# A change to a kernel

A Trainium2 kernel in raw Bass. Each change is traced through the code before it is run; then its result is given, and at the end why.

## The inputs

From the reference program:

~~~python
kernel_name = 'mk_adaln_d1_jaxref_r8_41a9a2'
_drawn_inputs = setup_inputs
def setup_inputs(seed: int=0):
    np.random.seed(seed)
    _w = jnp.asarray
    def _L0_attn_setup():
        import jax, jax.numpy as jnp
        import numpy as np
        NUM_HEADS = 16
        key = jax.random.key(seed)
        k1, k2, k3 = jax.random.split(key, 3)
        B, S, H = (2, 256, 256)
        x = jax.random.normal(k1, (B, S, H), dtype=jnp.float32)
        lim_qkv = (6.0 / (H + 3 * H)) ** 0.5
        lim_out = (6.0 / (H + H)) ** 0.5
        Wqkv = jax.random.uniform(k2, (3 * H, H), jnp.float32, -lim_qkv, lim_qkv)
        bqkv = jnp.zeros((3 * H,), jnp.float32)
        Wout = jax.random.uniform(k3, (H, H), jnp.float32, -lim_out, lim_out)
        bout = jnp.zeros((H,), jnp.float32)
        return {'x': x, 'Wqkv': Wqkv, 'bqkv': bqkv, 'Wout': Wout, 'bout': bout}
    _L0_attn_in = _L0_attn_setup()
    def _L0_ffn_setup():
        import jax, jax.numpy as jnp
        import numpy as np
        E, H, I = (8, 256, 512)
        TOP_K = 1
        B, S = (1, 256)
        key = jax.random.key(seed)
        ks = jax.random.split(key, 7)
        std = 0.02
        return {'hidden_states': jax.random.normal(ks[0], (B, S, H), dtype=jnp.float32), 'router_w': jax.random.normal(ks[1], (E, H), dtype=jnp.float32) * std, 'gate_up_proj': jax.random.normal(ks[2], (E, H, 2 * I), dtype=jnp.float32) * std, 'down_proj': jax.random.normal(ks[3], (E, I, H), dtype=jnp.float32) * std, 'shared_gate_w': jax.random.normal(ks[4], (H, I), dtype=jnp.float32) * std, 'shared_up_w': jax.random.normal(ks[5], (H, I), dtype=jnp.float32) * std, 'shared_down_w': jax.random.normal(ks[6], (I, H), dtype=jnp.float32) * std}
    _L0_ffn_in = _L0_ffn_setup()
    _L0_c = _w((lambda *s: np.random.randn(*s).astype(np.float32) * 0.05)(4, 256))
    _L0_wmod = _w((lambda *s: np.random.randn(*s).astype(np.float32) * 0.05)(256, 6 * 256) * 256 ** (-0.5))
    _d = {'L0_attn_x': _L0_attn_in['x'], 'L0_attn_Wqkv': _L0_attn_in['Wqkv'], 'L0_attn_bqkv': _L0_attn_in['bqkv'], 'L0_attn_Wout': _L0_attn_in['Wout'], 'L0_attn_bout': _L0_attn_in['bout'], 'L0_ffn_router_w': _L0_ffn_in['router_w'], 'L0_ffn_gate_up_proj': _L0_ffn_in['gate_up_proj'], 'L0_ffn_down_proj': _L0_ffn_in['down_proj'], 'L0_ffn_shared_gate_w': _L0_ffn_in['shared_gate_w'], 'L0_ffn_shared_up_w': _L0_ffn_in['shared_up_w'], 'L0_ffn_shared_down_w': _L0_ffn_in['shared_down_w'], 'L0_c': _L0_c, 'L0_wmod': _L0_wmod}
    _x0 = _d['L0_attn_x']
    _d['L0_attn_x'] = jax.random.normal(jax.random.fold_in(jax.random.key(seed), 1), (4, 512, 256), dtype=_x0.dtype)
    del _x0
    return _d
def setup_inputs(seed=0):
    import zlib
    import numpy as np
    out = dict(_drawn_inputs(seed))
    spreads = {'L0_attn_bqkv': (0.0, 0.309), 'L0_attn_bout': (0.0, 0.332)}
    factors = {'L0_ffn_router_w': 8.0,
     'L0_ffn_gate_up_proj': 8.0,
     'L0_ffn_down_proj': 8.0,
     'L0_ffn_shared_gate_w': 8.0,
     'L0_ffn_shared_up_w': 8.0,
     'L0_ffn_shared_down_w': 8.0}
    for name, (base, spread) in spreads.items():
        noise = np.random.default_rng([zlib.crc32(name.encode()), seed]).standard_normal(out[name].shape)
        drawn = base * np.exp(spread * noise) if base else spread * noise
        out[name] = jnp.asarray(drawn.astype(out[name].dtype))
    for name, factor in factors.items():
        out[name] = (out[name] * factor).astype(out[name].dtype)
    return out
~~~

## The kernel

This version passes the check below. Parts that the changes do not touch are left out, as marked.

~~~python
import numpy as np
import concourse.bass as bass
from concourse import mybir
from contextlib import ExitStack
F32, F16, BF16, I32 = mybir.dt.float32, mybir.dt.float16, mybir.dt.bfloat16, mybir.dt.int32
U32 = mybir.dt.uint32
ALU = mybir.AluOpType
ACT = mybir.ActivationFunctionType
AX = mybir.AxisListType
P = 128
B, S, H = 4, 512, 256
NH, HD = 16, 16
E, I = 8, 512
TT = S // P
# ... lines 15 to 22 left out
ROW = 520
OOB = 1 << 20
NEG = -1e30
UNITS = 11
BU = 4 * UNITS
CUM = [4, 8, 10, 11]
STEP = 1024
GR = 4
YR = 4
NEAR = 3
GAP = 10240
SPLIT_AT = 5
DEEP = 1
POOL_UNITS = (9, 11, 13, 15)
# ... lines 37 to 42 stand in the diff
    return [(0, 0, 4), (1, 0, 2), (1, 2, 2)] + [(t, i, 1) for t in (2, 3) for i in range(4)]
def key_units():
    return [(0, i, 1) for i in range(4)] + [(1, i, 1) for i in range(4)] + [(2, 0, 2), (2, 2, 2), (3, 0, 4)]
SIDE = [(1, "max", 0, 1), (4, "v", 1, 0), (5, "stats1", 2, 0), (6, "v", 1, 1),
        (9, "attn", -1, 0), (10, "norm1", 2, 0), (11, "attn", -1, 1),
        (14, "turn", 2, 0), (16, "turn", 2, 1), (19, "out", -1, 0), (21, "out", -1, 1),
        (22, "stats2", -1, 0), (23, "qk", 2, 0), (25, "scale2", -1, 0), (25, "qk", 2, 1), (26, "max", 1, 0),
        (27, "scale2", -1, 1), (28, "parts2", -1, 0), (29, "scale2", -1, 2), (29, "qk", 2, 2),
        (30, "parts2", -1, 1), (31, "scale2", -1, 3), (31, "qk", 2, 3), (33, "parts2", -1, 2),
        (35, "parts2", -1, 3), (20, "bias", 0, 0), (38, "h2", -1, 0), (40, "h2", -1, 1),
        (42, "route", -1, 0)]
LAST = [(3, "up", 0, 0), (7, "hidden", 0, 0), (8, "up", 0, 1), (12, "hidden", 0, 1), (13, "up", 0, 2),
        (17, "hidden", 0, 2), (18, "up", 0, 3), (24, "hidden", 0, 3), (28, "down", 0, 0),
        (31, "down", 0, 1)]
def side_jobs(b, n):
    early = 6 if b < 0 else 0
    jobs = [(job, b + d, part) for at, job, d, part in SIDE
            if at - (min(early, at - 2) if d == 2 else 0) == n and 0 <= b + d < B]
    if b == B - 1:
        jobs += [(job, c, part) for at, job, c, part in LAST if at == n]
    return jobs
def build(nc, x, wqkvT, bqkv, bqkc, woutT, bout, rwT, gup, down, sgw, suw, sdw, cT, wmod, out):
    ctx = ExitStack()
    with ctx:
        def sb(name, shape, dt=F32):
            return ctx.enter_context(nc.sbuf_tensor(name, shape, dt))
        def sem(name):
            return ctx.enter_context(nc.semaphore(name))
        qk_d = nc.dram_tensor("qk_d", [2, 2, NH, 3, HD, S], F16).ap()
        ng_d = nc.dram_tensor("ng_d", [2, 2, 2, 32, P], F16).ap()
        mod_d = nc.dram_tensor("mod_d", [B, 4 * H], F32).ap()
        gb_d = nc.dram_tensor("gb_d", [B, H], F32).ap()
        xs_d = nc.dram_tensor("xs_d", [RT * P, ROW // 2], U32).ap()
        W = sb("W", [P, (E + 1) * WX + GAP], F16)
        x_sb = sb("x_sb", [P, NT, H])
        row = sb("row", [P, NT, ROW], F16)
        row32 = row[:, :, :].bitcast(F32)
        h2T = sb("h2T", [P, 2, KC, B * S], F16)
        stage = sb("stage", [P, 3, STEP])
        ffn = W[:, NEAR * WX:NEAR * WX + GAP].bitcast(F32)
        probs = W[:, (E + 1) * WX:(E + 1) * WX + GAP].bitcast(F32)
        gbb = sb("gbb", [P, B, H])
        boutb = sb("boutb", [P, H])[:, :]
# ... lines 86 to 93 stand in the diff
        iw_i = sb("iw_i", [P, E], I32)
        ij_i = sb("ij_i", [P, NT], I32)
        it_i = sb("it_i", [P, RT], I32)
        iw = sb("iw", [P, E])
        ij = sb("ij", [P, NT])
        it = sb("it", [P, RT])
        cs = sb("cs", [P, 2, KC, B])
        sac = sb("sac", [P, KC, B])
        cac = sb("cac", [P, KC, B])
        bqk = sb("bqk", [P, 4])
        st1 = sb("st1", [P, NT, 6])
        mv1 = sb("mv1", [P, NT, 2])
        ve1 = sb("ve1", [P, NT])
# ... lines 107 to 112 left out
        rw16 = sb("rw16", [P, 2, KC, E], F16)
        lg = sb("lg", [P, NT, E])
        mx = sb("mx", [P, 2, 2, 32])
        mx_v = mx[:, :, :, :].rearrange("p r f (two i t) -> p r f two i t", two=2, i=4)
        negm = sb("negm", [32, 2, P], F16)
        rec = sb("rec", [P, 2, NH])
# ... lines 119 to 122 left out
        oh16 = sb("oh16", [P, NT, E], F16)
# ... lines 124 to 127 left out
        base = sb("base", [P, E])
# ... lines 129 to 136 left out
        fillb = sb("fillb", [P, ROW], F16)
        fill = fillb[:, :]
        at = [0]
        def early(cols, dt=F32):
            n = cols * (2 if dt == F32 else 1)
            v = W[:, at[0]:at[0] + n]
            at[0] += n
            return v.bitcast(F32) if dt == F32 else v
        wq16 = early(2 * KC * 3 * H, F16).rearrange("p (s k n) -> p s k n", s=2, k=KC)
        xn = early(TT * H).rearrange("p (t n) -> p t n", t=TT)
        h1 = early(2 * KC * S, F16).rearrange("p (s k n) -> p s k n", s=2, k=KC)
        h32 = early(KC * S).rearrange("p (k n) -> p k n", k=KC)
        q32 = h32
        bvb = early(H)
# ... lines 151 to 157 stand in the diff
        OTs = early(2 * S).rearrange("p (r n) -> p r n", r=2)
        an = early(TT * H).rearrange("p (t n) -> p t n", t=TT)
        aT = early(2 * KC * S, F16).rearrange("p (s k n) -> p s k n", s=2, k=KC)
        bc = early(2 * 3 * H).rearrange("p (r n) -> p r n", r=2)
        o1 = early(TT * H).rearrange("p (t n) -> p t n", t=TT)
        h2f = o1
        assert at[0] <= (E + 1) * WX
        pt_at = [0, 4 * 512, 4 * 896, 4 * 1152]
        PT = [probs[:, pt_at[j]:pt_at[j] + 4 * (S - P * j)].rearrange("p (i n) -> p i n", i=4)
              for j in range(TT)]
        wm = stage[:, :, :].rearrange("p a b -> p (a b)").rearrange("p (k n) -> p k n", k=KC)
        hs = h2T[:, :, :, :].rearrange("p a b c -> p (a b c)").bitcast(F32)
        wq_s = hs[:, 0:KC * 3 * H].rearrange("p (k n) -> p k n", k=KC)
# ... lines 171 to 176 left out
        hT = ffn[:, 4 * I:8 * I].bitcast(F16).rearrange("p (s f n) -> p s f n", s=2, f=FC)
        yo = ffn[:, 8 * I:9 * I].rearrange("p (r n) -> p r n", r=2)
        xT = [h2T[:, 0, n, 3 * S:4 * S] for n in range(2)]
        gbr = [h2T[:, n // 2, n % 2, S:2 * S].bitcast(F32) for n in range(GR)]
        ry = [h2T[:, n // 2, n % 2, 2 * S:3 * S].bitcast(F32) for n in range(YR)]
        rhT = hT.rearrange("p s f n -> p (s f n)").rearrange("p (r s f n) -> p r s f n", r=4, s=2, f=FC)[:, 0:2]
        bank = [ctx.enter_context(nc.psum_tensor(f"bank{i}", [P, 512], F32)) for i in range(8)]
        S0, S1, T0, T1, T2, OTb, M0, M1 = bank
        SB = [S0, S1, T2]
        def t_bank(N):
            return [T0, T1][N % 2] if N < BU * (B - 1) else [T0, T1, T2][N % 3]
        s_const = sem("s_const")
        s_c = sem("s_c")
        s_wm = sem("s_wm")
        s_wmr = sem("s_wmr")
        s_wq = sem("s_wq")
        s_wo = sem("s_wo")
        s_bias = sem("s_bias")
        s_x = [sem(f"s_xin{b}") for b in range(B)]
# ... lines 196 to 202 stand in the diff
        s_md = sem("s_md")
        s_bc = [sem(f"s_bc{r}") for r in range(2)]
        s_gbb = sem("s_gbb")
        s_wh = sem("s_wh")
        s_wl = sem("s_wl")
        s_mv = sem("s_mv")
        s_rstd = sem("s_rstd")
        s_xn = sem("s_xn")
        s_xt = sem("s_xt")
        s_h1h = sem("s_h1h")
        s_h32 = sem("s_h32")
        s_h1l = sem("s_h1l")
        s_qkv = sem("s_qkv")
# ... lines 216 to 222 left out
        s_s1 = sem("s_s1")
        s_mx = sem("s_mx")
# ... lines 225 to 227 left out
        s_ng = [[sem(f"s_ng{r}_{f}") for f in range(2)] for r in range(2)]
# ... lines 229 to 261 left out
        s_hid = sem("s_hid")
        s_hh = sem("s_hh")
        s_hl = sem("s_hl")
# ... lines 265 to 311 left out
        def staged(n):
            if slot(n) < 3:
                return stage[:, slot(n), :].rearrange("p (s n) -> p s n", s=4)
            return h2T[:, :, :, 0:S].bitcast(F32).rearrange("p a k n -> p (a k) n")
        def loaded_count(n):
            return 32 * sum(slot(m) == slot(n) for m in range(n + 1))
        def weights(n, part):
            e, u = unit_list[n]
            c = place(e) + STEP * u + part * WE
# ... lines 321 to 324 left out
        def early_splits(b, gr):
            if b == B - 2:
                return range(gr, gr + 1) if gr < 3 else range(0)
            if b == B - 1:
                return range(3 + 2 * gr, 5 + 2 * gr) if gr < 3 else range(0)
# ... lines 330 to 336 left out
        def _(sp):
# ... lines 338 to 346 left out
            sp.dma_start(wo_s, woutT.rearrange("(k p) n -> p k n", p=P)).then_inc(s_wo, 16)
            sp.dma_start(rw_s[:, :, :], rwT.rearrange("(k p) n -> p k n", p=P)).then_inc(s_wo, 16)
            for b in range(1, B):
                sp.dma_start(x_sb[:, TT * b:TT * (b + 1), :],
                             x[b].rearrange("(t p) n -> p t n", p=P)).then_inc(s_x[b], 16)
            def qk_out(b, f):
                r = b % 2
                for a, j, part in ((0, 0, 0), (0, 2, 0), (1, 0, 2), (1, 1, 2), (0, 1, 1), (1, 2, 3)):
                    if (a, j) == (0, 0):
                        sp.wait_ge(s_qh, 4 * b + 2 * (f + 1))
                    if (a, j) == (0, 1):
                        sp.wait_ge(s_ql, 4 * b + 2 * (f + 1))
                    sp.dma_start(qk_d[r, a, 8 * f:8 * f + 8, j], qk16[:, part, f]).then_inc(s_qkw[r][f], 16)
# ... lines 360 to 375 stand in the diff
                r = b % 2
                if b >= 2:
                    sp.wait_ge(s_rl, TT * (b - 1))
                sp.dma_start(bc[:, r, :], mod_d[b, 0:3 * H].partition_broadcast(P)).then_inc(s_bc[r], 16)
            def maxima_out(b, f):
                sp.wait_ge(s_neg, 2 * b + f + 1)
                sp.dma_start(ng_d[b % 2, f].rearrange("s p q -> p s q"), negm[:, :, :]).then_inc(s_ngw, 16)
            def maxima(b, f):
                r = b % 2
# ... lines 385 to 391 stand in the diff
                    sp.wait_ge(s_mp, 1)
                before = [m for m in range(n) if slot(m) == slot(n)]
                if before:
                    sp.wait_ge(*split_done(before[-1]))
                elif n >= 12:
                    sp.wait_ge(s_u, FC)
                dst, s = staged(n), s_eld[slot(n)]
                if e == E and u < 2:
                    dst = dst.rearrange("p s n -> p (s n)")
                    sp.dma_start(dst[:, 0:I], sgw[u * P:(u + 1) * P, :]).then_inc(s, 16)
                    sp.dma_start(dst[:, I:2 * I], suw[u * P:(u + 1) * P, :]).then_inc(s, 16)
                elif e == E:
                    sp.dma_start(dst, sdw.rearrange("(f p) n -> p f n", p=P)).then_inc(s, 32)
                elif u < 2:
                    sp.dma_start(dst, gu_v[e, u].rearrange("p (s n) -> p s n", s=4)).then_inc(s, 32)
                else:
                    sp.dma_start(dst, dn_v[e]).then_inc(s, 32)
            qk_out(0, 0)
            stacks(0, 0)
            qk_out(0, 1)
            stacks(0, 1)
            loaded = 0
            for b in range(-1, B):
                if b >= 0:
                    maxima_out(b, 1)
# ... lines 417 to 423 stand in the diff
                                 ).then_inc(s_fill, 16)
                while loaded < {-1: 0, 0: 3, 1: 3, 2: 6, 3: 12}[b]:
                    expert_load(loaded)
                    loaded += 1
                if b < 0:
                    qk_out(1, 0)
                    stacks(1, 0)
                if b + 1 < B:
                    maxima_out(b + 1, 0)
                    maxima(b + 1, 0)
                if 2 <= b + 2 < B:
                    qk_out(b + 2, 0)
                    stacks(b + 2, 0)
# ... lines 437 to 467 left out
                sp.dma_start(row[:, q, :].bitcast(U32), xs_d[P * r:P * (r + 1), :]).then_inc(s_ld[q], 16)
        @block.gpsimd
        def _(po):
            g = nc.gpsimd
            n_po = [0]
            def link(ins):
                n_po[0] += 1
                ins.then_inc(s_po, 1)
                po.wait_ge(s_po, n_po[0])
            link(g.memset(ident[:, :], 0.0))
            link(g.affine_select(out=ident[:, :], in_=ident[:, :], compare_op=ALU.not_equal, fill=1.0,
                                 base=0, pattern=[[-1, P]], channel_multiplier=1))
            g.tensor_copy(ident16[:, :], ident[:, :])
# ... lines 481 to 496 stand in the diff
                g.memset(onesE[:, :], 1.0)
                link(g.memset(tri16[:, :], 1.0))
                g.affine_select(out=tri16[:, :], in_=tri16[:, :], compare_op=ALU.is_ge, fill=0.0,
                                base=-1, pattern=[[1, P]], channel_multiplier=-1)
                g.iota(iw_i[:, :], pattern=[[-1, E]], base=E, channel_multiplier=0)
                g.iota(ij_i[:, :], pattern=[[P, NT]], base=0, channel_multiplier=0)
                link(g.iota(it_i[:, :], pattern=[[1, RT]], base=0, channel_multiplier=0))
                g.tensor_copy(iw[:, :], iw_i[:, :])
                g.tensor_copy(ij[:, :], ij_i[:, :])
                g.tensor_copy(it[:, :], it_i[:, :])
                g.iota(row32[:, :, 257].bitcast(I32), pattern=[[P, NT]], base=0, channel_multiplier=1)
                g.iota(row32[:, :, 258].bitcast(I32), pattern=[[1, B], [0, TT]], base=0, channel_multiplier=0)
                link(g.memset(row32[:, :, 259], 0.0))
            def rstd(ve, mv, rs, b, ready, done):
                c = slice(TT * b, TT * (b + 1))
                po.wait_ge(ready, b + 1)
                link(g.tensor_scalar(ve[:, c], mv[:, c, 1], EPS, 0.0, ALU.add, ALU.add))
                g.tensor_tensor(rs[:, c], ve[:, c], neghalf[:, :], ALU.pow).then_inc(done, 1)
            def modulation_rows(part):
                if part == 0:
                    po.wait_ge(s_mr, 2)
                    g.tensor_copy(m4[:, H:2 * H], mraw[:, H:2 * H])
                    g.tensor_scalar(m4[:, 2 * H:3 * H], mraw[:, 2 * H:3 * H], 1.0, 0.0, ALU.add, ALU.add)
                gate = slice(3 * H * part, 3 * H * part + H)
                sign, size = m4t[:, 0:H], m4t[:, H:2 * H]
                link(g.tensor_scalar(sign, mraw[:, gate], 0.0, 2.0, ALU.is_ge, ALU.mult))
# ... lines 523 to 526 left out
                if part == 0:
                    link(i)
                else:
                    i.then_inc(s_m4, 1)
                    po.wait_ge(s_m4, 1)
            def h_low(b, k):
                po.wait_ge(s_h32, KC * b + k + 1)
                if b and k == 0:
                    po.wait_ge(s_qkv, 6 * b)
                g.tensor_tensor(h1[:, 1, k], h32[:, k], h1[:, 0, k], ALU.subtract).then_inc(s_h1l, 1)
            def qk_low(b, u):
                po.wait_ge(s_q32, 4 * b + u + 1)
                if b and u % 2 == 0:
                    po.wait_ge(s_qkw[(b - 1) % 2][u // 2], 16 * 6 * ((b - 1) // 2 + 1))
                g.tensor_tensor(qk16[:, 2 * (u % 2) + 1, u // 2], q32[:, u % 2],
                                qk16[:, 2 * (u % 2), u // 2], ALU.subtract).then_inc(s_ql, 1)
            def bias_x(b):
                po.wait_ge(s_bc[b % 2], 16 * (b // 2 + 1))
                po.wait_ge(s_xn, TT * (b + 1))
                if b == 0:
                    po.wait_ge(s_bias, 48)
# ... lines 548 to 551 left out
                g.tensor_copy(ve1[0:1, 0:1], ve1[0:1, 0:1]).then_inc(s_xb, 1)
            def mask(G, j):
                po.wait_ge(s_exp, UNITS * G + CUM[j])
                d = PT[j][:, :, 0:P]
                g.affine_select(out=d, in_=d, compare_op=ALU.is_ge, fill=0.0, base=0,
                                pattern=[[0, 4], [1, P]], channel_multiplier=-1).then_inc(s_msk, 1)
            def modulate2(b, t):
                po.wait_ge(s_hm, TT * b + t + 1 - (2 if b == B - 1 else 0))
                link(g.tensor_tensor(h2f[:, t], h2f[:, t], bc[:, b % 2, 2 * H:3 * H], ALU.mult))
                g.tensor_tensor(h2f[:, t], h2f[:, t], bc[:, b % 2, H:2 * H], ALU.add).then_inc(s_h2, 1)
            def split_low(n):
                po.wait_ge(s_eh, n + 1)
                link(g.tensor_scalar(staged(n), staged(n), WS, 0.0, ALU.mult, ALU.add))
                g.tensor_tensor(weights(n, 1), staged(n), weights(n, 0), ALU.subtract).then_inc(s_elp, 1)
            rstd(ve1, mv1, rs1, 0, s_mv, s_rstd)
# ... lines 567 to 571 left out
            for b in range(-1, B):
                for n in range(BU):
# ... lines 574 to 581 left out
                    for job, c, k in side_jobs(b, n):
                        if job == "stats1":
                            rstd(ve1, mv1, rs1, c, s_mv, s_rstd)
# ... lines 585 to 600 left out
            po.wait_ge(s_pos, 1)
            po.wait_ge(s_srow, 1)
            po.wait_ge(s_fill, 16 * (B - 1))
# ... lines 604 to 606 left out
            def gate_rows(r):
                po.wait_ge(s_ld[r % NT], 16 * (r // NT + 1))
                if r == 0:
                    po.wait_ge(s_u, FC * B)
                if r >= GR:
                    po.wait_ge(s_rye, r - GR + 1)
# ... lines 613 to 617 left out
            po.wait_ge(s_out, 16 * B)
            for r in range(RT):
                po.wait_ge(s_rye, r + 1)
                g.indirect_dma_start(out.rearrange("b s n -> (b s) n"),
                                     bass.IndirectOffsetOnAxis(ap=row32[:, r % NT, 257:258].bitcast(U32), axis=0),
                                     ry[r % YR], None, bounds_check=B * S - 1, oob_is_err=False,
# ... lines 624 to 626 left out
                po.wait_ge(s_add, 16 * (r + 1))
        @block.scalar
        def _(ac):
# ... lines 630 to 638 left out
            def h_parts(b, k):
# ... lines 640 to 645 left out
                for dst, s in ((h1[:, 0, k], s_h1h), (h32[:, k], s_h32)):
                    a.activation(dst, side_bank("turn", b, k)[:, :], ACT.Identity, bias=sac[:, k, b:b + 1],
                                 scale=cac[:, k, b:b + 1]).then_inc(s, 1)
            def qk_parts(b, u):
# ... lines 650 to 657 left out
                for dst, s in ((qk16[:, 2 * isk, u // 2], s_qh), (q32[:, u % 2], s_q32)):
                    a.activation(dst, side_bank("qk", b, u)[:, :], ACT.Identity,
                                 bias=bqk[:, 2 * isk + u // 2:2 * isk + u // 2 + 1],
                                 scale=1.0 / WS if isk else 0.25 / WS).then_inc(s, 1)
            def exps(N):
                G, n = N // UNITS, N % UNITS
                j, i, m = KU[n]
                w = S - P * j
                ac.wait_ge(s_st, N + 1)
                if i == 0 and G:
                    ac.wait_ge(s_pv, 4 * (G - 1) + j + 1)
                a.activation(PT[j][:, i:i + m, :],
                             t_bank(N)[:, 0:m * w].rearrange("p (i n) -> p i n", i=m),
# ... lines 671 to 690 left out
            def h2_high(b):
                ac.wait_ge(s_ht, 2 * b + 1)
                a.activation(h2T[:, 0, :, S * b:S * (b + 1)],
                             side_bank("h2", b, 0)[:, :].bitcast(F16).rearrange("p (k n) -> p k n", k=KC),
# ... lines 695 to 730 left out
            for c, bk in enumerate((T0, T1)):
                a.activation(mraw[:, 512 * c:512 * (c + 1)], bk[0:B, :], ACT.Copy).then_inc(s_mr, 1)
            other_high()
            for b in range(-1, B):
                for n in range(BU):
                    G = NG * b + n // UNITS
# ... lines 737 to 795 left out
        def _(ve):
            v = nc.vector
            n_dv = [0]
            def link(ins):
                n_dv[0] += 1
                ins.then_inc(s_dv, 1)
                ve.wait_ge(s_dv, n_dv[0])
# ... lines 803 to 819 left out
            def v_out(b, k):
                ve.wait_ge(s_qkv, 6 * b + 5 + k)
                if k == 0 and b == 0:
                    ve.wait_ge(s_const, 3)
                if k == 0 and b >= 2:
                    ve.wait_ge(s_pv, 16 * (b - 1))
                for t in (2 * k, 2 * k + 1):
                    dst = v1[b % 2][:, NH * 17 * t:NH * 17 * (t + 1)].rearrange("p (h d) -> p h d", d=17)
                    src = M1[:, H * (t % 2):H * (t % 2 + 1)].rearrange("p (h d) -> p h d", d=HD)
                    v.scalar_tensor_tensor(dst[:, :, 0:HD], src, 1.0 / WS,
                                           bvb.rearrange("p (h d) -> p h d", d=HD),
# ... lines 831 to 834 left out
                v.tensor_copy(sac[:, :, :], T2[:, 0:8].rearrange("p (k b) -> p k b", k=KC))
                v.tensor_scalar(cac[:, :, :], T2[:, 8:16].rearrange("p (k b) -> p k b", k=KC),
                                1.0, None, ALU.add)
                v.tensor_scalar(bqk[:, 0:2], bqk[:, 0:2], 0.25, None, ALU.mult).then_inc(s_col, 1)
            def low_qkv():
                ve.wait_ge(s_wh, 1)
                v.scalar_tensor_tensor(wq16[:, 1], wq_s, WS, wq16[:, 0], ALU.mult,
                                       ALU.subtract).then_inc(s_wl, 1)
            def low_others():
                ve.wait_ge(s_wh, 3)
                v.scalar_tensor_tensor(wo16[:, 1], wo_s, WS, wo16[:, 0], ALU.mult, ALU.subtract)
                v.scalar_tensor_tensor(rw16[:, 1], rw_s[:, :, :], WS, rw16[:, 0], ALU.mult,
                                       ALU.subtract).then_inc(s_wl, 1)
            def maxima(N):
# ... lines 849 to 855 stand in the diff
                v.tensor_reduce(mx_v[:, b % 2, hp0 // 4, par, i:i + m, t],
                                SB[N % 3][:, 0:m * w].rearrange("p (i n) -> p i n", i=m),
                                AX.X, ALU.max).then_inc(s_mx, 1)
            def negate(b, f):
                ve.wait_ge(s_mt, 2 * b + f + 1)
                if b or f:
                    ve.wait_ge(s_ngw, 16 * (2 * b + f))
                link(v.tensor_scalar(negm[:, 0], M1[0:32, 0:P], -1.0, None, ALU.mult))
                v.scalar_tensor_tensor(negm[:, 1], M1[0:32, 0:P], -1.0, negm[:, 0], ALU.mult,
                                       ALU.subtract).then_inc(s_neg, 1)
            def normalise(G):
                b, gr = G // NG, G % NG
                ve.wait_ge(s_rt, G + 1)
                if b and gr == 0:
                    ve.wait_ge(s_at, KC * b)
                src = M0[:, :].rearrange("p (t i d) -> p t i d", t=TT, i=4)
                r = rec[:, G % 2, :].rearrange("p (t i) -> p t i", t=TT)
                link(v.reciprocal(r, src[:, :, :, HD]))
                par, hp0 = group_heads(gr)
                dst = an.rearrange("p t (h two d) -> p two t h d", two=2, d=HD)[:, par, :, hp0:hp0 + 4]
                v.tensor_tensor(dst, src[:, :, :, 0:HD], r.unsqueeze(3).to_broadcast([P, TT, 4, HD]),
# ... lines 877 to 917 left out
            def h2_low(b):
                ve.wait_ge(s_ht, 2 * b + 2)
                v.tensor_copy(h2T[:, 1, :, S * b:S * (b + 1)],
                              side_bank("h2", b, 1)[:, :].bitcast(F16).rearrange("p (k n) -> p k n", k=KC)
# ... lines 922 to 955 left out
            def shared_out(b, half):
                for t in (2 * half, 2 * half + 1):
                    n = TT * b + t
                    if b < DEEP:
                        y = M1[:, H * (t % 2):H * (t % 2 + 1)]
                        ve.wait_ge(s_y, TT * b + 2 * half + 2)
                    else:
                        y = [T0, T1, T2, OTb][t][:, 0:H]
                        ve.wait_ge(s_y, n + 1)
                    if n == 0:
                        ve.wait_ge(s_gbb, 16)
                    if n >= 2:
                        ve.wait_ge(s_x3, n - 1)
                    v.scalar_tensor_tensor(yo[:, n % 2], y, 1.0 / WS, gbb[:, b],
                                           ALU.mult, ALU.mult).then_inc(s_ye, 1)
                for t in (2 * half, 2 * half + 1):
                    add_shared(TT * b + t)
            stats1(0)
# ... lines 974 to 984 stand in the diff
                    if b + 1 < B:
                        maxima(BU * (b + 1) + n)
                    if n % UNITS == 7 and G > 0:
                        normalise(G - 1)
                    if b < 0 and n == 22:
                        low_others()
                    for job, c, k in side_jobs(b, n):
                        if job == "max":
                            negate(c, k)
                        elif job == "v":
                            v_out(c, k)
                        elif job == "stats1":
                            stats1(c)
# ... lines 998 to 1009 left out
                        elif job == "h2" and k == 1:
                            h2_low(c)
                        elif job == "route":
                            logits(c)
                        elif job == "up":
                            hidden(FC * c + k)
                        elif job == "hidden":
                            hidden_low(FC * c + k)
                        elif job == "down":
                            shared_out(c, k)
                    if n % UNITS == (SPLIT_AT if b == B - 1 else 8):
                        for u in early_splits(b, n // UNITS):
                            split_low(u)
# ... lines 1023 to 1029 stand in the diff
                                     ALU.is_equal))
                link(v.tensor_tensor(ohw[:, :, :], oh[:, :, :], iw[:, :].unsqueeze(1).to_broadcast([P, NT, E]),
                                     ALU.mult))
                link(v.tensor_reduce(wtop[:, :], ohw[:, :, :], AX.X, ALU.max))
                link(v.tensor_tensor(oh[:, :, :], ohw[:, :, :], wtop[:, :].unsqueeze(2).to_broadcast([P, NT, E]),
                                     ALU.is_equal))
                v.tensor_copy(oh16[:, :, :], oh[:, :, :]).then_inc(s_oh, 1)
            def slots():
                ve.wait_ge(s_rank, 1)
                count = OTb[:, 0:E]
                rank = T2[:, 0:NT * E].rearrange("p (t e) -> p t e", t=NT)
                link(v.tensor_tensor(cmpc[:, :, :], count.unsqueeze(2).to_broadcast([P, E, NT]),
                                     ij[:, :].unsqueeze(1).to_broadcast([P, E, NT]), ALU.is_gt))
                link(v.tensor_reduce(ntile[:, :], cmpc[:, :, :], AX.X, ALU.add))
                link(v.tensor_tensor_scan(ends[:, :], onesE[:, :], ntile[:, :], 0.0, ALU.mult, ALU.add))
                link(v.tensor_tensor(base[:, :], ends[:, :], ntile[:, :], ALU.subtract))
                link(v.tensor_scalar(base[:, :], base[:, :], float(P), None, ALU.mult))
                link(v.tensor_tensor(posf[:, :, :], rank, base[:, :].unsqueeze(1).to_broadcast([P, NT, E]),
# ... lines 1048 to 1051 left out
                link(v.tensor_tensor(tec[:, :, :], it[:, :].unsqueeze(2).to_broadcast([P, RT, E]),
                                     ends[:, :].unsqueeze(1).to_broadcast([P, RT, E]), ALU.is_ge))
# ... lines 1054 to 1095 left out
            def rows_in(r):
# ... lines 1097 to 1099 left out
                v.tensor_copy(xT[r % 2], T0[:, 0:256].bitcast(F16)).then_inc(s_rxe, 1)
# ... lines 1101 to 1130 left out
        def _(pe):
            t_ = nc.tensor
            def split_mm(outp, pairs, **kw):
                prods = [p for (ah, al, bh, bl) in pairs for p in ((ah, bh), (ah, bl), (al, bh))]
                for n, (l, r) in enumerate(prods):
                    i = t_.matmul(outp, l, r, start=(n == 0), stop=(n == len(prods) - 1), **kw)
                return i
            def modulation_columns():
                pe.wait_ge(s_sc, 1)
                pe.wait_ge(s_wm, 16)
                for c in range(4):
                    for k in range(KC):
                        i = t_.matmul(T2[:, 4 * c:4 * c + 4], wm[:, k, P * c:P * (c + 1)], cs[:, 1, k],
                                      start=(k == 0), stop=(k == KC - 1))
                i.then_inc(s_mc, 1)
            def modulation_rows():
                pe.wait_ge(s_wmr, 16)
                for c, bk in enumerate((T0, T1)):
                    for k in range(KC):
                        i = t_.matmul(bk[0:B, :], cs[:, 1, k], wm[:, k, 512 * (c + 1):512 * (c + 2)],
# ... lines 1151 to 1153 left out
            def take_bank(job, c, k):
                if last_job:
                    pe.wait_ge(*released(*last_job[-1]))
                last_job.append((job, c, k))
            def turn(b, k):
                pe.wait_ge(s_xn, TT * (b + 1))
                for t in range(TT):
                    i = t_.transpose(side_bank("turn", b, k)[:, P * t:P * (t + 1)], xn[:, t, P * k:P * (k + 1)], ident[:, :])
                i.then_inc(s_xt, 1)
            def project_qk(b, u):
                pe.wait_ge(s_wl, 1)
                pe.wait_ge(s_h1l, KC * (b + 1))
                c = H * (u % 2) + P * (u // 2)
                split_mm(side_bank("qk", b, u)[:, :], [(wq16[:, 0, k, c:c + P], wq16[:, 1, k, c:c + P], h1[:, 0, k], h1[:, 1, k])
                                    for k in range(KC)]).then_inc(s_qkv, 1)
            def project_v(b, half):
                for t in (2 * half, 2 * half + 1):
                    sl = slice(P * t, P * (t + 1))
                    i = split_mm(M1[:, H * (t % 2):H * (t % 2 + 1)],
                                 [(h1[:, 0, k, sl], h1[:, 1, k, sl], wq16[:, 0, k, 2 * H:3 * H],
                                   wq16[:, 1, k, 2 * H:3 * H]) for k in range(KC)])
                i.then_inc(s_qkv, 1)
            def scores(N):
# ... lines 1177 to 1183 stand in the diff
                    pe.wait_ge(s_const, 2)
                    pe.wait_ge(s_q32, 4)
                if N == 2:
                    pe.wait_ge(s_col, 1)
                if N >= 3:
                    pe.wait_ge(s_mx, N - 2)
                w = P * (t + 1)
# ... lines 1191 to 1201 stand in the diff
            def scores_t(N):
                b, gr = N // BU, N % BU // UNITS
                j, i0, m = KU[N % UNITS]
                r = b % 2
                par, hp0 = group_heads(gr)
                if N % (BU // 2) == 0:
                    pe.wait_ge(s_ng[r][gr // 2], 16 * 2 * (b // 2 + 1))
                if N == 0:
                    pe.wait_ge(s_mr, 2)
                before = [n for n in range(max(N - 3, 0), N) if t_bank(n) is t_bank(N)]
                if before:
                    pe.wait_ge(s_exp, before[-1] + 1)
                if t_bank(N) is T2:
                    pe.wait_ge(s_mx, BU * B)
# ... lines 1216 to 1223 stand in the diff
                if gr == 0 and j == 0:
                    pe.wait_ge(s_v, TT * (b + 1))
                if j == 0 and G:
                    pe.wait_ge(s_ote, G)
                pe.wait_ge(s_msk, 4 * G + j + 1)
                par, hp0 = group_heads(gr)
                for i in range(4):
                    h = 2 * (hp0 + i) + par
                    c = 17 * (NH * j + h)
                    q = t_.matmul(OTb[32 * i:32 * i + 32, P * j:S], v1[b % 2][:, c:c + 32], PT[j][:, i],
                                  start=(j == 0), stop=(j == TT - 1), tile_position=(0, 32 * i),
                                  skip_group_check=True)
                q.then_inc(s_pv, 1)
            def turn_out(G):
# ... lines 1238 to 1240 left out
                for t in range(TT):
                    q = t_.transpose(M0[:, P * t:P * (t + 1)], OTs[:, G % 2, P * t:P * (t + 1)], ident[:, :])
                q.then_inc(s_rt, 1)
            def attn_turn(b, k):
# ... lines 1245 to 1247 left out
                for t in range(TT):
                    q = t_.transpose(side_bank("attn", b, k)[:, P * t:P * (t + 1)],
                                     an[:, t, P * k:P * (k + 1)], ident[:, :])
                q.then_inc(s_at, 1)
            def output(b, half):
# ... lines 1253 to 1255 left out
                for t in (2 * half, 2 * half + 1):
                    sl = slice(P * t, P * (t + 1))
                    split_mm(side_bank("out", b, half)[:, H * (t % 2):H * (t % 2 + 1)],
                             [(aT[:, 0, k, sl], aT[:, 1, k, sl], wo16[:, 0, k], wo16[:, 1, k])
                              for k in range(KC)]).then_inc(s_o, 1)
            def h2_turn(b, part):
                pe.wait_ge(s_rl, TT * (b + 1))
                o = side_bank("h2", b, part)[:, :].bitcast(F16)
                for k in range(KC):
                    for t in range(TT):
                        q = t_.transpose(o[:, S * k + P * t:S * k + P * (t + 1)],
                                         row[:, TT * b + t, H * part + P * k:H * part + P * (k + 1)],
                                         ident16[:, :])
                q.then_inc(s_ht, 1)
            def router(b):
                pe.wait_ge(s_hta, b + 1)
                pe.wait_ge(s_htd, b + 1)
                for t in range(TT):
                    sl = slice(S * b + P * t, S * b + P * (t + 1))
# ... lines 1275 to 1278 left out
            def we(e, part, k_or_f, lo, n, is_down=False):
                c = place(e) + part * WE + (KC * 2 * I + H * k_or_f if is_down else 2 * I * k_or_f) + lo
                return W[:, c:c + n]
            def shared_up(n):
                b, f = n // FC, n % FC
                tok = slice(S * b, S * (b + 1))
# ... lines 1285 to 1295 left out
                for half, bk, s in ((0, gk, s_g), (I, uk, s_u)):
                    split_mm(bk[:, :], [(we(E, 0, k, half + P * f, P), we(E, 1, k, half + P * f, P),
                                         h2T[:, 0, k, tok], h2T[:, 1, k, tok])
                                        for k in range(KC)]).then_inc(s, 1)
            def shared_down(b, half):
                pe.wait_ge(s_hl, FC * (b + 1))
                for t in (2 * half, 2 * half + 1):
# ... lines 1303 to 1315 left out
                    sl = slice(P * t, P * (t + 1))
                    split_mm(y, [(hT[:, 0, f, sl], hT[:, 1, f, sl], we(E, 0, f, 0, H, True),
                                  we(E, 1, f, 0, H, True)) for f in range(FC)]).then_inc(s_y, 1)
            pe.wait_ge(s_const, 1)
# ... lines 1320 to 1325 left out
            last_job.append(("qk", 0, 0))
            modulation_rows()
            for b in range(-1, B):
                for n in range(BU):
                    G = NG * b + n // UNITS
# ... lines 1331 to 1370 left out
            def ranks():
# ... lines 1372 to 1374 left out
                t_.matmul(rank, tri16[:, :], oh16[:, :, :].rearrange("p t e -> p (t e)"), start=True,
                          stop=False, skip_group_check=True)
                for t in range(NT - 1):
                    m = NT - 1 - t
                    t_.matmul(rank[:, E * (t + 1):].rearrange("p (t e) -> p t e", t=m), ones16[:, :],
                              oh16[:, t:t + 1, :].to_broadcast([P, m, E]), start=False, stop=(t == NT - 2),
                              skip_group_check=True)
                for t in range(NT):
                    q = t_.matmul(OTb[:, 0:E], ones16[:, :], oh16[:, t], start=(t == 0), stop=(t == NT - 1))
# ... lines 1384 to 1405 left out
            def rows_turn(r):
# ... lines 1407 to 1411 left out
                o = T0[:, 0:256].bitcast(F16)
                for c in range(4):
                    q = t_.transpose(o[:, P * c:P * (c + 1)], row[:, r % NT, P * c:P * (c + 1)], ident16[:, :])
                q.then_inc(s_rxt, 1)
            def up_half(r, off, half, bk, s):
                pairs = []
                for k in range(KC):
                    c = 2 * I * k + half
                    pairs.append((xT[r % 2][:, P * k:P * (k + 1)], xT[r % 2][:, H + P * k:H + P * (k + 1)],
                                  W[:, bass.ds(off + c, I)], W[:, bass.ds(off + (c + WE), I)]))
                split_mm(bk[:, :], pairs).then_inc(s, 1)
            def hidden_turn(r):
# ... lines 1424 to 1428 left out
                for f in range(FC):
                    q = t_.transpose(T1[:, P * f:P * (f + 1)], hid[:, r % 2, P * f:P * (f + 1)], ident[:, :])
                q.then_inc(s_rht, 1)
            def down_rows(r, off):
# ... lines 1433 to 1436 left out
                for f in range(FC):
                    c = KC * 2 * I + H * f
                    pairs.append((rhT[:, r % 2, 0, f], rhT[:, r % 2, 1, f],
# ... lines 1440 to 1446 left out
            for r in range(RT + 1):
                if r:
                    hidden_turn(r - 1)
                if r < RT:
                    offs[r] = t_.value_load(te_i[0:1, r:r + 1], min_val=0, max_val=E * WX + GAP)
# ... lines 1452 to 1467 left out
def kernel(L0_attn_x, L0_attn_Wqkv, L0_attn_bqkv, L0_attn_Wout, L0_attn_bout, L0_ffn_router_w,
# ... lines 1469 to 1480 left out
    for name in _INS:
        a = np.ascontiguousarray(given[name])
        arrays["in_" + name] = a
        args.append(nc.dram_tensor("in_" + name, a.shape, mybir.dt.from_np(a.dtype), kind="ExternalInput").ap())
    args.append(nc.dram_tensor("out_0", (B, S, H), F32, kind="ExternalOutput").ap())
# ... lines 1486 to 1488 left out
~~~

## The check

Each version is built for the chip and then run in the instruction-level simulator with its race detector on. The run must end, and the outputs must be finite and agree with the reference within bounds. A version can fail by a data race, a semaphore race, a deadlock, NaN or inf, wrong values, a read of memory that it has not written, or a refusal by the build. The simulator fills memory that was never written with NaN and refuses most reads of bytes that still belong to an earlier tile.

## Change 1, to the kernel above

~~~diff
--- before.py
+++ after.py
@@ -37,6 +37,8 @@
 NG = 4
 def group_heads(g):
     return g % 2, 4 * (g // 2)
+def other_heads(g):
+    return 1 - g % 2, 4 * (g // 2)
 def place(e):
     return (E - e) * WX + (GAP if E - e >= NEAR else 0)
 def query_units():
@@ -86,8 +88,8 @@
         bga = sb("bga", [P, H])[:, :]
         ident = sb("ident", [P, P])
         ident16 = sb("ident16", [P, P], F16)
-        identb = sb("identb", [P, P], BF16)
-        maskb = sb("maskb", [P, P], BF16)
+        pick = sb("pick", [P, 2, P], BF16)
+        maskb = sb("maskb", [P, P // 2], BF16)
         tri16 = sb("tri16", [P, P], F16)
         ones16 = sb("ones16", [P, P], F16)
         neghalf = sb("neghalf", [P, TT])
@@ -151,7 +153,7 @@
         qk16 = early(4 * 2 * S, F16).rearrange("p (a c n) -> p a c n", a=4, c=2)
         qs, ks, v1 = [], [], []
         for _ in range(2):
-            qs.append(early(NH * S, F16).rearrange("p (h two n) -> p h two n", two=2, n=S))
+            qs.append(early(NH // 2 * S, F16).rearrange("p (h n) -> p h n", n=S))
             ks.append(early(NH // 2 * S, F16).rearrange("p (h n) -> p h n", n=S))
             v1.append(early(TT * NH * 17 + 16))
         wo16 = early(2 * KC * H, F16).rearrange("p (s k n) -> p s k n", s=2, k=KC)
@@ -196,7 +198,7 @@
         s_sc = sem("s_sc")
         s_mc = sem("s_mc")
         s_col = sem("s_col")
-        s_zero = sem("s_zero")
+        s_ones = sem("s_ones")
         s_mp = sem("s_mp")
         s_mr = sem("s_mr")
         s_m4 = sem("s_m4")
@@ -360,16 +362,13 @@
             def stacks(b, f):
                 r = b % 2
                 sp.wait_ge(s_qkw[r][f], 16 * 6 * (b // 2 + 1))
-                if b == 0 and f == 0:
-                    sp.wait_ge(s_zero, 1)
-                if b == 1 and f == 0:
-                    sp.wait_ge(s_const, 4)
-                    sp.wait_ge(s_zero, 2)
+                if b < 2 and f == 0:
+                    sp.wait_ge(s_ones, b + 1)
                 if b >= 2:
                     sp.wait_ge(s_st, BU * (b - 2) + BU // 2 * (f + 1))
                 hp = slice(4 * f, 4 * f + 4)
                 for par in range(2):
-                    for a, dst in ((0, qs[r][:, :, par]), (1, ks[r])):
+                    for a, dst in ((0, qs[r]), (1, ks[r])):
                         src = qk_d[r, a].rearrange("(h two) j d n -> two (j d) h n", two=2)[par]
                         sp.dma_start(dst[64 * par:64 * par + 3 * HD, hp], src[:, hp]).then_inc(s_stk[r][f], 16)
             def mod_rows(b):
@@ -385,7 +384,8 @@
                 sp.wait_ge(s_ngw, 16 * (2 * b + f + 1))
                 src = ng_d[r, f].rearrange("s (two i t) q -> two s i (t q)", two=2, i=4)
                 for par in range(2):
-                    sp.dma_start(qs[r][P - 2:P, 4 * f:4 * f + 4, par], src[par]).then_inc(s_ng[r][f], 16)
+                    p0 = 64 * par + 3 * HD
+                    sp.dma_start(qs[r][p0:p0 + 2, 4 * f:4 * f + 4], src[par]).then_inc(s_ng[r][f], 16)
             def expert_load(n):
                 e, u = unit_list[n]
                 if n == 0:
@@ -417,7 +417,7 @@
                     maxima(b, 1)
                 if 0 <= b < B - 1:
                     if b == 0:
-                        sp.wait_ge(s_const, 5)
+                        sp.wait_ge(s_const, 4)
                     tiles = slice(8 * b, min(RT, 8 * (b + 1)))
                     sp.dma_start(xs_d.rearrange("(n p) w -> p n w", p=P)[:, tiles],
                                  fill.bitcast(U32).unsqueeze(1).to_broadcast([P, tiles.stop - tiles.start, ROW // 2])
@@ -481,16 +481,27 @@
             g.memset(neghalf[:, :], -0.5).then_inc(s_const, 1)
             po.wait_ge(s_const, 1)
             def constants():
-                link(g.tensor_copy(identb[:, :], ident[:, :]))
-                link(g.memset(maskb[:, :], 0.0))
-                g.affine_select(out=maskb[:, :], in_=maskb[:, :], compare_op=ALU.is_ge, fill=NEG,
-                                base=0, pattern=[[-1, P]], channel_multiplier=1).then_inc(s_const, 1)
+                link(g.memset(pick[:, :, :], 0.0))
+                for lo in (0, P // 2):
+                    rows = slice(lo, lo + P // 2)
+                    link(g.memset(maskb[rows, :], 0.0))
+                    link(g.affine_select(out=maskb[rows, :], in_=maskb[rows, :], compare_op=ALU.is_ge, fill=NEG,
+                                         base=0, pattern=[[-1, P // 2]], channel_multiplier=1))
+                    link(g.affine_select(out=maskb[rows, :], in_=maskb[rows, :], compare_op=ALU.not_equal, fill=NEG,
+                                         base=-(P // 2 - 1), pattern=[[0, P // 2]], channel_multiplier=1))
+                    for part, half in ((0, 0), (1, 0), (1, 1)):
+                        sel = pick[rows, part, 64 * half:64 * half + 64]
+                        link(g.affine_select(out=sel, in_=sel, compare_op=ALU.not_equal, fill=1.0,
+                                             base=0, pattern=[[-1, P // 2]], channel_multiplier=1))
+                    for part, half, value in ((0, 0, 0.0), (1, 0, 1.0), (1, 1, 0.0)):
+                        sel = pick[rows, part, 64 * half:64 * half + 64]
+                        link(g.affine_select(out=sel, in_=sel, compare_op=ALU.not_equal, fill=value,
+                                             base=-(P // 2 - 1), pattern=[[0, P // 2]], channel_multiplier=1))
+                g.tensor_copy(ve1[0:1, 0:1], ve1[0:1, 0:1]).then_inc(s_const, 1)
                 po.wait_ge(s_const, 2)
                 link(g.memset(v1[0], 1.0))
                 g.memset(v1[1], 1.0).then_inc(s_const, 1)
                 po.wait_ge(s_const, 3)
-                g.memset(qs[1].rearrange("p h two n -> p (h two n)").bitcast(F32), 0.0).then_inc(s_const, 1)
-                po.wait_ge(s_const, 4)
                 link(g.memset(fill, 0.0))
                 g.memset(fill[:, 514:516].bitcast(I32), OOB).then_inc(s_const, 1)
                 g.memset(ones16[:, :], 1.0)
@@ -849,7 +860,7 @@
                 b, gr = N // BU, N % BU // UNITS
                 t, i, m = QU[N % UNITS]
                 w = P * (t + 1)
-                par, hp0 = group_heads(gr)
+                par, hp0 = other_heads(gr)
                 ve.wait_ge(s_s1, N + 1)
                 if N % BU == 0 and b >= 2:
                     ve.wait_ge(s_mt, 2 * (b - 1))
@@ -974,11 +985,10 @@
             norm1(0)
             modulation_columns()
             low_qkv()
-            v.memset(qs[0].rearrange("p h two n -> p (h two n)").bitcast(F32), 0.0)
             for r in range(2):
                 for p0 in (32, 96):
                     i = v.memset(ks[r][p0:p0 + 32], 1.0)
-                i.then_inc(s_zero, 1)
+                i.then_inc(s_ones, 1)
             for b in range(-1, B):
                 for n in range(BU):
                     G = NG * b + n // UNITS
@@ -1023,7 +1033,7 @@
             normalise(NG * B - 1)
             def route():
                 ve.wait_ge(s_lg, B)
-                ve.wait_ge(s_const, 5)
+                ve.wait_ge(s_const, 4)
                 v.tensor_reduce(top[:, :], lg[:, :, :], AX.X, ALU.max).then_inc(s_top, 1)
                 ve.wait_ge(s_top, 1)
                 link(v.tensor_tensor(oh[:, :, :], lg[:, :, :], top[:, :].unsqueeze(2).to_broadcast([P, NT, E]),
@@ -1177,7 +1187,7 @@
                 b, gr = N // BU, N % BU // UNITS
                 t, i0, m = QU[N % UNITS]
                 r = b % 2
-                par, hp0 = group_heads(gr)
+                par, hp0 = other_heads(gr)
                 if N % (BU // 2) == 0:
                     pe.wait_ge(s_stk[r][gr // 2], 16 * 4 * (b // 2 + 1))
                 if N == 0:
@@ -1191,11 +1201,16 @@
                 bk = SB[N % 3]
                 for i in range(m):
                     hp = hp0 + i0 + i
-                    t_.matmul(bk[:, w * i:w * (i + 1)], qs[r][0:P - 2, hp, par, P * t:w],
-                              ks[r][0:P - 2, hp, 0:w], start=(i == 0), stop=False, skip_group_check=True)
-                t_.matmul(bk[:, 0:m * w].rearrange("p (i n) -> p i n", i=m)[:, :, w - P:w], identb[:, :],
-                          maskb[:, :].unsqueeze(1).to_broadcast([P, m, P]), start=False, stop=True,
-                          skip_group_check=True).then_inc(s_s1, 1)
+                    p0 = 64 * par
+                    t_.matmul(bk[:, w * i:w * (i + 1)], qs[r][p0:p0 + 3 * HD, hp, P * t:w],
+                              ks[r][p0:p0 + 3 * HD, hp, 0:w], start=(i == 0), stop=False, skip_group_check=True)
+                rows = slice(64 * par, 64 * par + 64)
+                for part in range(2):
+                    c = w - P + 64 * part
+                    q = t_.matmul(bk[:, 0:m * w].rearrange("p (i n) -> p i n", i=m)[:, :, c:c + 64],
+                                  pick[rows, part, :], maskb[rows, :].unsqueeze(1).to_broadcast([64, m, 64]),
+                                  start=False, stop=(part == 1), skip_group_check=True)
+                q.then_inc(s_s1, 1)
             def max_turn(b, f):
                 pe.wait_ge(s_mx, BU * b + BU // 2 * (f + 1))
                 t_.transpose(M1[0:32, 0:P], mx[:, b % 2, f], ident[:, :]).then_inc(s_mt, 1)
@@ -1216,8 +1231,9 @@
                 w = S - P * j
                 for i in range(m):
                     hp = hp0 + i0 + i
-                    q = t_.matmul(t_bank(N)[:, w * i:w * (i + 1)], ks[r][:, hp, P * j:P * (j + 1)],
-                                  qs[r][:, hp, par, P * j:S], start=True, stop=True)
+                    rows = slice(64 * par, 64 * par + 3 * HD + 2)
+                    q = t_.matmul(t_bank(N)[:, w * i:w * (i + 1)], ks[r][rows, hp, P * j:P * (j + 1)],
+                                  qs[r][rows, hp, P * j:S], start=True, stop=True)
                 q.then_inc(s_st, 1)
             def values(G, j):
                 b, gr = G // NG, G % NG
~~~

### Trace

1. Hunks in order.
- `other_heads(g)` added: parity `1 - g % 2`, same `hp0`.
- `identb` becomes `pick` [P,2,P] BF16; `maskb` becomes [P,64].
- `qs` loses its `two` dimension: `early(NH // 2 * S)` instead of `early(NH * S)`, twice. Every later `early` view of `W` moves.
- `s_zero` becomes `s_ones`.
- `stacks`: waits on `s_ones`; destination `qs[r]`.
- SP `maxima`: the negated maxima go to rows `64*par+48` and `+49`.
- fill wait `s_const` 5 becomes 4.
- `constants`: new `pick`/`maskb` construction, `qs[1]` memset gone, one `s_const` step fewer.
- Vector `maxima` and PE `scores`: `other_heads`.
- Vector prologue: `qs[0]` memset gone. `route` waits for 4.
- `scores`: K=48 operands, two mask matmuls of K=64. `scores_t`: K=50 operands.

2. Head order. Group gr of `scores` handles parity 1-gr%2, and Vector `maxima` uses the same function for the `mx_v` index. `max_turn(b, f)` waits for `BU*b + 22*(f+1)`, so both parities of `hp` 4f..4f+3 are in. `scores_t` and `values` keep `group_heads`. The swap closes.

3. Rows of the stacks. For par 0, DMA fills rows 0..47 of `qs` and `ks`, and `ng` fills `qs` rows 48, 49. For par 1 these are 64..111 and 112, 113. `ks` rows 48, 49, 112, 113 hold ones from `v.memset(ks[r][p0:p0 + 32], 1.0)` with p0 of 32 and 96. `scores_t` reads exactly 50 rows, so unwritten rows 50..63 are never read. The removed zeroing is not needed. `s_ones` reaches 1 after ks[0] and 2 after ks[1], and `stacks(b, 0)` waits for b+1, so the DMA over rows 32..47 follows the memset. `s_stk` still gets 4 DMAs per (r,f) and `s_ng` two.

4. Mask. `maskb` row p<63 holds NEG where i>p, and row 63 is all NEG. `pick` part 0: identity in half 0 with row 63 zero, half 1 zero. So columns 0..63 give NEG for c>q when q<63, and nothing for q=63 or q>=64. Part 1: half 0 is identity with row 63 all ones, so q<64 gets NEG (or 2·NEG, finite); half 1 is identity with row 63 zero, the triangle for q>=64. The two parts cover w-128..w-1. The math closes. If the affine index of rows 64..127 counted from partition 0 instead, both tensors would be zero there, and only an unmasked maximum would result, which softmax tolerates at moderate scores.

5. Semaphore `s_const`. GpSimd raises it 1, 2 (masks), 3 (`v1`), 4 (`fill`). Printed waits 2 in `scores`, 3 in `v_out`, 4 in SP and `route` match. The increment for 2 hangs on a copy of `ve1[0:1, 0:1]`; every earlier mask instruction passed `link`. Is that byte written? `rstd(ve1, mv1, rs1, 0, ...)` is the first call after the definitions and writes columns 0..3 under `link`; the call of `constants()` is in lines left out, and no printed line before `rstd` calls it. No fault is visible.

6. PE legality. Row starts are 0 or 64 with 48, 50 or 64 rows, and the Trainium skill ("TensorE: Matmul & The Clock Gate") puts row tiles at 0/32/64/96 according to where the operands start. Could two row tiles write one bank at once? All matmuls of one `scores(N)` use one `par`, and reuse of the bank waits for `s_mx` N-2. `scores_t` uses T0/T1, with T2 only after `s_mx >= BU*B`, and waits for `s_exp`. The hazard closes.

7. Addresses in `W`, in F16 columns, with KC=2, FC=4. wq16 0..3072, xn ..5120, h1 ..7168, h32 ..9216, bvb ..9728, qk16 ..13824. One `v1` takes (4·16·17+16)·2 = 2208.
Before: qs[0] 13824..22016, ks[0] ..26112, v1[0] ..28320, qs[1] 28320..36512.
After: qs[0] 13824..17920, ks[0] ..22016, v1[0] ..24224, qs[1] 24224..28320, ks[1] ..32416, v1[1] ..34624.

8. Does something outside `early` overlay this range? `ffn = W[:, NEAR * WX:NEAR * WX + GAP]`. WX is in lines left out, but `we` needs 2·2·512 + 4·256 = 3072 columns per part and there are two parts, so WX is at least 6144; the old early total of 55104 fits 9·6144 = 55296. With 6144, `ffn` starts at 18432. `hT = ffn[:, 4 * I:8 * I]` is 22528..26624, and `yo = ffn[:, 8 * I:9 * I]` is 26624..27648. Before the change the end 27648 lay below qs[1] at 28320, so only the r=0 buffers were overlaid. Now 24224..27648 lies inside qs[1]. A WX larger by a few hundred columns, all SBUF could allow, would still leave `hT` across qs[1].

9. Are both alive together? `side_jobs` adds `LAST` when b == B-1 = 3: `hidden` of chunk 0 at n=7, then 12, 17, 24. On Vector these call `hidden_low(FC * c + k)`. Its body is left out; `shared_down` reads `hT[:, 0, f]` and `hT[:, 1, f]` after `s_hl`, so both halves must be filled by then. In the same iterations the batch whose `scores_t` runs is b=3, r=1, and the reads are `qs[r][rows, hp, P * j:S]` for groups 0..3 through n=43. Those stacks were loaded once by `stacks(3, f)` and nothing reloads them.

10. Numbers for f=0: `hT[:, 1, 0]` is 24576..25088. In qs[1] that is offset 352..864: head pair 0 columns 352..511 and head pair 1 columns 0..351. Group 0 of batch 3 reads head pair 0 columns 384..511 at unit 10 (j=3), and group 1 (par 1, rows 64..113) reads head pairs 0 and 1 again at n of 11 upward. Later f values reach 26624, head pairs up to 4, and pair 4 is read by groups 2 and 3.

11. Does a wait keep the writer back? A wait, such as one on `s_st` or `s_pv`, through the last group that reads these bytes, group 1, would be needed before n=7's job. The chunk-0 pipeline needs shared_up at n=3 and the activation, and `down` at n=28 must have its results, while Vector still has `normalise` for later groups to do in that loop. A wait for all of batch 3's `scores_t` at n=7 would block Vector before `normalise` of groups that PE itself needs. The printed constraint on the old layout never required such an ordering, because the ranges were disjoint. PE's reads near units 7..10 of group 0 and early group 1 have no printed edge to this write either; reads later in the batch may follow it and get hidden activations as queries.

12. Other overlays: early splits in batch 3 cover units 3..8, with shared weights at place 0 and presumably the next two experts up to 18432. They now reach ks[0] at 17920, whose last `scores_t` is in batch 2. That overlap looks dead. The trailing buffers only moved down and were shortened in total to 46912, within the assert.

13. Weighing. Masks, parity, ones rows and counts hold. The shrink of `qs` slides qs[1] under `hT` and `yo`, which are filled while batch 3 still reads qs[1]. The forecast is an unordered Vector/ScalarE write against PE reads of the same SBUF bytes, reported as a race; wrong attention values for batch 3 would be the result otherwise.

Verdict before the run: it fails with a data race (chance of passing: 6 in 100).

### Result

The version failed with a data race.

~~~text
RaceCondition: Single-core race (core 0)
WRITE(W) without proper synchronization with prior op READ(W) which is PE instruction #1449, but this WRITE is only synchronized with PE instructions through #1448.
Prior Instruction I-5355 :  PE Matmult wait:S[s_mx]>=176 out=[dt.float32@bank4_set:[[512, 128], [1, 256]]] in=[dt.float16@W_set+24480:[[65536, 50], [1, 256]], dt.float16@W_set+28576:[[65536, 50], [1, 128]]] start_tensor_calc=True stop_tensor_calc=True tile_size=(64, 128) tile_position=(0, 0) 
Current Instruction I-2655 : DVE TensorTensor wait:S[s_hid]>=1 out=[dt.float16@W_set+24576:[[65536, 128], [1, 512]]] in=[dt.float32@W_set+10240:[[32768, 128], [1, 512]], dt.float16@W_set+22528:[[65536, 128], [1, 512]]] op=AluOpType.subtract  update:S[s_hl]++1
~~~

## Trying a fix

Steps 7 to 11 found this. I-5355 reads `qs[1]` at 24480..24735: head pair 0, columns 256..511, j=2. I-2655 writes `hT[:, 1, 0]` at 24576..25087. The row length 65536 fixes WX at 6144. The shortened `early` reservation set it off; the queries need their disjoint addresses back.

~~~diff
--- before.py
+++ after.py
@@ -154,5 +154,5 @@
         qs, ks, v1 = [], [], []
         for _ in range(2):
-            qs.append(early(NH // 2 * S, F16).rearrange("p (h n) -> p h n", n=S))
+            qs.append(early(NH * S, F16)[:, NH // 2 * S:NH * S].rearrange("p (h n) -> p h n", n=S))
             ks.append(early(NH // 2 * S, F16).rearrange("p (h n) -> p h n", n=S))
             v1.append(early(TT * NH * 17 + 16))
~~~

The compact stack takes the upper half of its old reservation: `qs[1]` at 32416..36511, beyond `ffn`, which ends at 28672. `ks` and `v1` regain their old addresses, and the total returns to 55104 of 55296. Pairs 4 to 7 were already read there by group 3, so later overlays meet no later last read. The new mask and 64-row operands could still hide a fault, but the message points only to placement. Chance of passing: 86 in 100.

The patched version passed the check.

The run confirms that separate addresses remove the race; the patched version was not run on a chip. It cures the fault and gives up the columns freed in `W`, two runs of 4096 that no carved view uses. The forecast's "no later last read" is false byte by byte: 34464..34975 held pair 6, parity 0, last read in group 2, and now holds pair 4, which group 3 reads too. Expert 5 is placed over part of these bytes, at 28672..34815; what orders its weights after group 3 stands in left-out lines, so only the pass speaks for it. No run tested the mask hunk alone.

## Why change 1 failed

A range that a running offset carves and a fixed overlay of the same tensor may share bytes only if an ordering, across engines a wait or a chain of waits, puts the last use of the one before the first write of the other. Between `qs[1]` and `hT` or `yo` none was needed before the change: `qs[1]` began at 28320, past the end of `yo` at 27648.

A chip is exposed too. The Trainium skill ("Trainium Architecture — The Big Picture") says engines synchronize only through semaphores and calls unsynced access to the same memory a real hazard. A late PE read would take hidden values as queries; not run.

The trace in hindsight. Steps 7 to 10 decided it and hold. The message settles the WX that step 8 assumed and proves the missing wait that step 11 inferred.

Step 4's doubt about rows 64..127 stays open: by its own argument softmax tolerates an unmasked maximum, so a pass does not decide it. Step 5 rested on the unseen call of `constants()`. Step 12 guessed that the early splits reaching `ks[0]` at 17920 are harmless, and it passed over `v1[0]`, which moved from 26112..28320, partly under the end of `hT` and under `yo`, to 22016..24224, partly under the start of `hT` at 22528. The patched version moves `ks[0]` back to 22016 and `v1[0]` to 26112, so the pass tests neither of these new overlaps.

To carry over. When a buffer carved by a running offset changes size, recompute every later view and compare it with fixed-address overlays of the same tensor, asking for each new overlap what orders the last use of the bytes before the next owner's first write.
